# Block-major layout for the stored count tiles, and the turned-tile stores moved from the sync queue to the GpSimd queue

A Trainium2 kernel in raw Bass, reviewed for correctness before it was run.

## The reference

~~~python
import numpy as np
import jax
import jax.numpy as jnp
def _softmax(x, axis=-1):
    return jax.nn.softmax(x, axis=axis)
def _gelu(x):
    return jax.nn.gelu(x, approximate=True)
def _silu(x):
    return jax.nn.silu(x)
def _sigmoid(x):
    return jax.nn.sigmoid(x)
def _layernorm(x, axis=-1, eps=1e-05):
    m = jnp.mean(x, axis=axis, keepdims=True)
    v = jnp.var(x, axis=axis, keepdims=True)
    return (x - m) / jnp.sqrt(v + eps)
def _scatter_add(tgt, idx, src, axis=0):
    return tgt.at[idx].add(src)
def _segment_sum(src, seg, n):
    return jax.ops.segment_sum(src, seg, n)
kernel_name = 'mk_gnn_resnorm_d4_gnn_r16_346903'
def setup_inputs(seed: int=0):
    np.random.seed(seed)
    _w = jnp.asarray
    def _rec_inputs():
        import jax
        import jax.numpy as jnp
        _gk = jax.random.key(seed)
        x = -0.000202 + 1 * jax.random.normal(jax.random.fold_in(_gk, 1), (6250, 128), jnp.float32)
        _s = jax.random.randint(jax.random.fold_in(_gk, 2), (50000,), 0, 6250, jnp.int32)
        _d = jax.random.randint(jax.random.fold_in(_gk, 3), (50000,), 0, 6250, jnp.int32)
        _loop = jnp.arange(6250, dtype=jnp.int32)
        src = jnp.concatenate([_s, _d, _loop])
        dst = jnp.concatenate([_d, _s, _loop])
        _o = jnp.argsort(dst, stable=True)
        src = src[_o]
        dst = dst[_o]
        edge_attr_128 = -8.16379e-05 + 0.999858 * jax.random.normal(jax.random.fold_in(_gk, 12), (106250, 128), jnp.float32)
        edge_weight = jax.random.uniform(jax.random.fold_in(_gk, 14), (106250,), jnp.float32, 0.0, 0.999998)
        return (x, src, dst, edge_attr_128, edge_weight)
    x, src, dst, edge_attr_128, edge_weight = _rec_inputs()
    def _L0_gnn_setup():
        import jax, jax.numpy as jnp
        import numpy as np
        N_NODES = 3125
        N_EDGES = 50000
        DIM = 128
        N_LAYERS = 3
        BN_EPS = 1e-05
        def _batchnorm(h, gamma, beta):
            mu = jnp.mean(h, axis=0)
            var = jnp.var(h, axis=0)
            return gamma * (h - mu) * jax.lax.rsqrt(var + BN_EPS) + beta
        key = jax.random.key(seed)
        ks = jax.random.split(key, 12)
        x = jax.random.normal(ks[0], (N_NODES, DIM), dtype=jnp.float32)
        edge_index = jax.random.randint(ks[1], (2, N_EDGES), 0, N_NODES, dtype=jnp.int64)
        W1 = jax.random.normal(ks[2], (N_LAYERS, DIM, DIM), dtype=jnp.float32) * 0.05
        b1 = jnp.zeros((N_LAYERS, DIM), dtype=jnp.float32)
        g1 = jnp.ones((N_LAYERS, DIM), dtype=jnp.float32)
        be1 = jnp.zeros((N_LAYERS, DIM), dtype=jnp.float32)
        W2 = jax.random.normal(ks[3], (N_LAYERS, DIM, DIM), dtype=jnp.float32) * 0.05
        b2 = jnp.zeros((N_LAYERS, DIM), dtype=jnp.float32)
        gbn = jnp.ones((N_LAYERS - 1, DIM), dtype=jnp.float32)
        bbn = jnp.zeros((N_LAYERS - 1, DIM), dtype=jnp.float32)
        return {'x': x, 'edge_index': edge_index, 'W1': W1, 'b1': b1, 'g1': g1, 'be1': be1, 'W2': W2, 'b2': b2, 'gbn': gbn, 'bbn': bbn}
    _L0_gnn_all = _L0_gnn_setup()
    _L0_gnn_in = {k: v for k, v in _L0_gnn_all.items() if k in ('W1', 'b1', 'g1', 'be1', 'W2', 'b2', 'gbn', 'bbn')}
    del _L0_gnn_all
    def _L1_gnn_setup():
        import jax, jax.numpy as jnp
        import numpy as np
        N_NODES = 6250
        DIM = 128
        N_EDGES = 40000
        key = jax.random.key(seed)
        k_x, k_e, k_w1, k_b1, k_w2, k_b2 = jax.random.split(key, 6)
        x = jax.random.normal(k_x, (N_NODES, DIM), dtype=jnp.float32)
        edge_index = jax.random.randint(k_e, (2, N_EDGES), 0, N_NODES, dtype=jnp.int64)
        s = 1.0 / np.sqrt(DIM)
        W1 = jax.random.uniform(k_w1, (DIM, DIM), minval=-s, maxval=s, dtype=jnp.float32)
        b1 = jax.random.uniform(k_b1, (DIM,), minval=-s, maxval=s, dtype=jnp.float32)
        W2 = jax.random.uniform(k_w2, (DIM, DIM), minval=-s, maxval=s, dtype=jnp.float32)
        b2 = jax.random.uniform(k_b2, (DIM,), minval=-s, maxval=s, dtype=jnp.float32)
        return {'x': x, 'edge_index': edge_index, 'W1': W1, 'b1': b1, 'W2': W2, 'b2': b2}
    _L1_gnn_all = _L1_gnn_setup()
    _L1_gnn_in = {k: v for k, v in _L1_gnn_all.items() if k in ('W1', 'b1', 'W2', 'b2')}
    del _L1_gnn_all
    def _L2_gnn_setup():
        import jax, jax.numpy as jnp
        import numpy as np
        N_NODES = 6250
        N_EDGES = 37500
        DIM = 128
        BN_EPS = 1e-05
        key = jax.random.key(seed)
        k = jax.random.split(key, 6)
        x = jax.random.normal(k[0], (N_NODES, DIM), dtype=jnp.float32)
        ei = jax.random.randint(k[1], (2, N_EDGES), 0, N_NODES, dtype=jnp.int64)
        W_l = jax.random.normal(k[2], (DIM, DIM), dtype=jnp.float32) * 0.05
        b_l = jnp.zeros((DIM,), dtype=jnp.float32)
        W_r = jax.random.normal(k[3], (DIM, DIM), dtype=jnp.float32) * 0.05
        gamma = jnp.ones((DIM,), dtype=jnp.float32)
        beta = jnp.zeros((DIM,), dtype=jnp.float32)
        return {'x': x, 'ei': ei, 'W_l': W_l, 'b_l': b_l, 'W_r': W_r, 'gamma': gamma, 'beta': beta}
    _L2_gnn_all = _L2_gnn_setup()
    _L2_gnn_in = {k: v for k, v in _L2_gnn_all.items() if k in ('W_l', 'b_l', 'W_r', 'gamma', 'beta')}
    del _L2_gnn_all
    def _L3_gnn_setup():
        import jax, jax.numpy as jnp
        import numpy as np
        N_NODES = 3125
        N_EDGES = 50000
        D = 128
        EPS = 1e-12
        key = jax.random.key(seed)
        ks = jax.random.split(key, 12)
        s = 1.0 / np.sqrt(D)
        return {'node_features': jax.random.normal(ks[0], (N_NODES, D), jnp.float32), 'edge_features': jax.random.normal(ks[1], (N_EDGES, D), jnp.float32), 'src': jax.random.randint(ks[2], (N_EDGES,), 0, N_NODES, jnp.int32), 'dst': jax.random.randint(ks[3], (N_EDGES,), 0, N_NODES, jnp.int32), 'edge_weight_raw': jax.random.uniform(ks[4], (N_EDGES,), jnp.float32), 'W_pool': jax.random.normal(ks[5], (D, D), jnp.float32) * s, 'b_pool': jnp.zeros((D,), jnp.float32), 'W1_self': jax.random.normal(ks[6], (D, D), jnp.float32) * s, 'W1_neigh': jax.random.normal(ks[7], (D, D), jnp.float32) * s, 'b1': jnp.zeros((D,), jnp.float32), 'W2_self': jax.random.normal(ks[8], (D, D), jnp.float32) * s, 'W2_neigh': jax.random.normal(ks[9], (D, D), jnp.float32) * s, 'b2': jnp.zeros((D,), jnp.float32)}
    _L3_gnn_all = _L3_gnn_setup()
    _L3_gnn_in = {k: v for k, v in _L3_gnn_all.items() if k in ('W_pool', 'b_pool', 'W1_self', 'W1_neigh', 'b1', 'W2_self', 'W2_neigh', 'b2')}
    del _L3_gnn_all
    return {'x': x, 'src': src, 'dst': dst, 'edge_attr_128': edge_attr_128, 'edge_weight': edge_weight, 'L0_gnn_W1': _L0_gnn_in['W1'], 'L0_gnn_b1': _L0_gnn_in['b1'], 'L0_gnn_g1': _L0_gnn_in['g1'], 'L0_gnn_be1': _L0_gnn_in['be1'], 'L0_gnn_W2': _L0_gnn_in['W2'], 'L0_gnn_b2': _L0_gnn_in['b2'], 'L0_gnn_gbn': _L0_gnn_in['gbn'], 'L0_gnn_bbn': _L0_gnn_in['bbn'], 'L1_gnn_W1': _L1_gnn_in['W1'], 'L1_gnn_b1': _L1_gnn_in['b1'], 'L1_gnn_W2': _L1_gnn_in['W2'], 'L1_gnn_b2': _L1_gnn_in['b2'], 'L2_gnn_W_l': _L2_gnn_in['W_l'], 'L2_gnn_b_l': _L2_gnn_in['b_l'], 'L2_gnn_W_r': _L2_gnn_in['W_r'], 'L2_gnn_gamma': _L2_gnn_in['gamma'], 'L2_gnn_beta': _L2_gnn_in['beta'], 'L3_gnn_W_pool': _L3_gnn_in['W_pool'], 'L3_gnn_b_pool': _L3_gnn_in['b_pool'], 'L3_gnn_W1_self': _L3_gnn_in['W1_self'], 'L3_gnn_W1_neigh': _L3_gnn_in['W1_neigh'], 'L3_gnn_b1': _L3_gnn_in['b1'], 'L3_gnn_W2_self': _L3_gnn_in['W2_self'], 'L3_gnn_W2_neigh': _L3_gnn_in['W2_neigh'], 'L3_gnn_b2': _L3_gnn_in['b2']}
def reference(x, src, dst, edge_attr_128, edge_weight, L0_gnn_W1, L0_gnn_b1, L0_gnn_g1, L0_gnn_be1, L0_gnn_W2, L0_gnn_b2, L0_gnn_gbn, L0_gnn_bbn, L1_gnn_W1, L1_gnn_b1, L1_gnn_W2, L1_gnn_b2, L2_gnn_W_l, L2_gnn_b_l, L2_gnn_W_r, L2_gnn_gamma, L2_gnn_beta, L3_gnn_W_pool, L3_gnn_b_pool, L3_gnn_W1_self, L3_gnn_W1_neigh, L3_gnn_b1, L3_gnn_W2_self, L3_gnn_W2_neigh, L3_gnn_b2):
    import jax
    import jax.numpy as jnp
    def _L0_gnn_ref(x, edge_index, W1, b1, g1, be1, W2, b2, gbn, bbn):
        import jax, jax.numpy as jnp
        import numpy as np
        N_NODES = 3125
        N_EDGES = 50000
        DIM = 128
        N_LAYERS = 3
        BN_EPS = 1e-05
        def _batchnorm(h, gamma, beta):
            mu = jnp.mean(h, axis=0)
            var = jnp.var(h, axis=0)
            return gamma * (h - mu) * jax.lax.rsqrt(var + BN_EPS) + beta
        src, dst = (edge_index[0], edge_index[1])
        n = x.shape[0]
        h = x
        for i in range(N_LAYERS):
            agg = jax.ops.segment_sum(h[src], dst, num_segments=n)
            z = h + agg
            z = z @ W1[i] + b1[i]
            z = jax.nn.relu(_batchnorm(z, g1[i], be1[i]))
            z = z @ W2[i] + b2[i]
            if i < N_LAYERS - 1:
                z = jax.nn.relu(_batchnorm(z, gbn[i], bbn[i]))
            h = z
        norm = jnp.linalg.norm(h, axis=-1, keepdims=True)
        return h / jnp.maximum(norm, 1e-12)
    def _L1_gnn_ref(x, edge_index, W1, b1, W2, b2):
        import jax, jax.numpy as jnp
        import numpy as np
        N_NODES = 6250
        DIM = 128
        N_EDGES = 40000
        row, col = (edge_index[0], edge_index[1])
        n = x.shape[0]
        msg = x[col]
        summed = jax.ops.segment_sum(msg, row, num_segments=n)
        deg = jax.ops.segment_sum(jnp.ones((row.shape[0],), x.dtype), row, num_segments=n)
        agg = summed / jnp.maximum(deg, 1.0)[:, None]
        h = jax.nn.relu(agg @ W1.T + b1)
        return h @ W2.T + b2
    def _L2_gnn_ref(x, ei, W_l, b_l, W_r, gamma, beta):
        import jax, jax.numpy as jnp
        import numpy as np
        N_NODES = 6250
        N_EDGES = 37500
        DIM = 128
        BN_EPS = 1e-05
        src, dst = (ei[0], ei[1])
        n = x.shape[0]
        msg_sum = jax.ops.segment_sum(x[src], dst, num_segments=n)
        deg = jax.ops.segment_sum(jnp.ones_like(dst, dtype=x.dtype), dst, num_segments=n)
        agg = msg_sum / jnp.clip(deg, 1.0, None)[:, None]
        h = agg @ W_l.T + b_l + x @ W_r.T
        mu = jnp.mean(h, axis=0)
        var = jnp.mean(jnp.square(h - mu), axis=0)
        hn = (h - mu) * jax.lax.rsqrt(var + BN_EPS) * gamma + beta
        return jax.nn.relu(hn) + x
    def _L3_gnn_ref(node_features, edge_features, src, dst, edge_weight_raw, W_pool, b_pool, W1_self, W1_neigh, b1, W2_self, W2_neigh, b2):
        import jax, jax.numpy as jnp
        import numpy as np
        N_NODES = 3125
        N_EDGES = 50000
        D = 128
        EPS = 1e-12
        N = node_features.shape[0]
        deg = jax.ops.segment_sum(jnp.ones_like(edge_weight_raw), dst, num_segments=N)
        wsum = jax.ops.segment_sum(edge_weight_raw, dst, num_segments=N)
        w = edge_weight_raw / jnp.maximum(wsum, EPS)[dst]
        feat = jax.nn.relu(node_features @ W_pool + b_pool)
        msg = feat[src] * w[:, None]
        neigh = jax.ops.segment_max(msg, dst, num_segments=N)
        neigh = jnp.where(deg[:, None] > 0, neigh, 0.0)
        rst = node_features @ W1_self + neigh @ W1_neigh + b1
        nrm = jnp.linalg.norm(rst, axis=1, keepdims=True)
        rst = rst / jnp.maximum(nrm, EPS)
        h = jax.nn.relu(rst)
        msg2 = h[src] * w[:, None]
        neigh2 = jax.ops.segment_sum(msg2, dst, num_segments=N) / jnp.maximum(deg, 1.0)[:, None]
        out = jax.nn.relu(h @ W2_self + neigh2 @ W2_neigh + b2)
        return out
    edge_index = jnp.stack([src, dst])
    x = _layernorm(x + _L0_gnn_ref(x, edge_index, L0_gnn_W1, L0_gnn_b1, L0_gnn_g1, L0_gnn_be1, L0_gnn_W2, L0_gnn_b2, L0_gnn_gbn, L0_gnn_bbn), axis=-1)
    x = _layernorm(x + _L1_gnn_ref(x, edge_index, L1_gnn_W1, L1_gnn_b1, L1_gnn_W2, L1_gnn_b2), axis=-1)
    x = _layernorm(x + _L2_gnn_ref(x, edge_index, L2_gnn_W_l, L2_gnn_b_l, L2_gnn_W_r, L2_gnn_gamma, L2_gnn_beta), axis=-1)
    x = _layernorm(x + _L3_gnn_ref(x, edge_attr_128, src, dst, edge_weight, L3_gnn_W_pool, L3_gnn_b_pool, L3_gnn_W1_self, L3_gnn_W1_neigh, L3_gnn_b1, L3_gnn_W2_self, L3_gnn_W2_neigh, L3_gnn_b2), axis=-1)
    return x
_drawn_inputs = setup_inputs
def setup_inputs(seed=0):
    import zlib
    import numpy as np
    out = dict(_drawn_inputs(seed))
    spreads = {'L0_gnn_b1': (0.0, 2.0),
     'L0_gnn_g1': (1.0, 0.6),
     'L0_gnn_be1': (0.0, 0.549),
     'L0_gnn_b2': (0.0, 0.34),
     'L0_gnn_gbn': (1.0, 0.569),
     'L0_gnn_bbn': (0.0, 0.665),
     'L2_gnn_b_l': (0.0, 2.0),
     'L2_gnn_gamma': (1.0, 0.2),
     'L2_gnn_beta': (0.0, 0.1),
     'L3_gnn_b_pool': (0.0, 2.0),
     'L3_gnn_b1': (0.0, 2.0),
     'L3_gnn_b2': (0.0, 0.1)}
    factors = {'edge_weight': 38.92,
     'L1_gnn_b1': 3.089,
     'L3_gnn_W_pool': 28.875,
     'L3_gnn_W1_neigh': 8.0,
     'L3_gnn_W2_neigh': 21.384,
     'L3_gnn_W1_self': 8.0}
    for name, (base, spread) in spreads.items():
        noise = np.random.default_rng([zlib.crc32(name.encode()), seed]).standard_normal(out[name].shape)
        drawn = base * np.exp(spread * noise) if base else spread * noise
        out[name] = jnp.asarray(drawn.astype(out[name].dtype))
    for name, factor in factors.items():
        out[name] = (out[name] * factor).astype(out[name].dtype)
    return out
~~~

## The kernel before

This version passed the check below.

Parts that the change does not touch are left out, as marked.

~~~python
import numpy as np
from contextlib import ExitStack
import concourse.bass as bass
from concourse import mybir
N = 6250
E = 106250
D = 128
GT = 8
G = 2 * -(-E // (2 * 128 * GT))
T = G * GT
EP = T * 128
GE = GT * 128
W = 128
NR = N + 150
BLK = 625
NBLK = N // BLK
TN = 125
TPB = BLK // TN
BIG = 3.0e38
CHUNK = -(-N // (G // 2))
CPIECE = 1 << 22
CROW = 32000
CJ = 640
SUBJ = 5
NSUB = 10
NPAN = 4
HALF = 375
TW = SUBJ * BLK
KEYW = 8192.0
SPARE_GAP = 32
KRW = GE + 256
NWP = 2
DONE_AT = tuple(11 + 21 * (c // 2) + 11 * (c % 2) for c in range(NBLK - 1)) + (G,)
PART_AT = {DONE_AT[c] + 2 + d: c * NBLK + d for c in range(NBLK - 1) for d in range(NBLK)}
ZPARTS = 5
ZBUILT = 7
ND = 5
NTILE = N // TN
BPT = TN // ND
BPC = BLK // ND
HOTW = 256
HOT_SIZES = (4, 4, 4, 4, 4, 4, 1)
NHOT = len(HOT_SIZES)
HOT_AT = {0: 0, 1: 1, 3: 2, 4: 3, 6: 4, 7: 5, 9: 6}
HOT_RING = 4
WIN = 128
ZEROS_AT = {"dense1": (1,) * 10, "taken1": 5, "dense2": (0,) * 10}
NCAST = 3
ON_DVE = (1, 3, 6, 8)
HALO = 63
HL = T // 2
HWIDE = HL + 2 * HALO
LANE = -(-HL // 3)
SHARES_FROM = 6
SHARES_TURN = SHARES_FROM + HL // GT
FAR = 1000.0
BN_EPS = 1e-5
NORM_EPS = 1e-12
def build_program(nc, a, out):
    F32, I32, BF16 = mybir.dt.float32, mybir.dt.int32, mybir.dt.bfloat16
    ALU, ACT, AX = mybir.AluOpType, mybir.ActivationFunctionType, mybir.AxisListType
    ctx = ExitStack()
    with ctx:
        def sb(name, shape, dt=F32):
            return ctx.enter_context(nc.sbuf_tensor(name, shape, dt))
        def sem(name):
            return ctx.enter_context(nc.semaphore(name))
        table = nc.dram_tensor("table", [NR, D], F32).ap()
        start_penalty = nc.dram_tensor("start_penalty", [G, GE], F32).ap()
        counts = nc.dram_tensor("counts", [NTILE, 128, N], BF16).ap()
        turned = nc.dram_tensor("turned", [NBLK, 128, NBLK * TW], BF16).ap()
        shares = nc.dram_tensor("shares", [NBLK + 1, CPIECE], F32).ap()
        shares_flat = shares.rearrange("c (e o) -> (c e) o", o=1)
        blank = nc.dram_tensor("blank", [128, 6400], F32).ap()
        degree_rows = nc.dram_tensor("degree_rows", [2, N], F32).ap()
        F32R = mybir.dt.float32r
        def sb_with(name, shape, also, dt=F32R):
            at = -(-nc.sbuf_base // 32) * 32
            tile = sb(name, *shape)
            return tile, nc.alloc_sbuf_tensor_at(also, [128, tile.shape[1] * 4 // 4], dt, offset=at)
        X, CX = sb_with("X", ([128, N],), "CX")
        HH_at = -(-nc.sbuf_base // 32) * 32
        HH, XH = sb_with("HH", ([128, 6400],), "XH")
        AA = sb("AA", [128, 6400])
        BB, CB = sb_with("BB", ([128, 6400],), "CB")
        H, A, B = HH[:, 0:N + W], AA[:, 0:N + W], BB[:, 0:N]
        DEG, XL = sb_with("DEG", ([128, 6400],), "XL")
        WS = H
        PAN = sb("PAN", [128, 6400])
        gbuf = [PAN[:, b * GT * D:(b + 1) * GT * D].rearrange("p (k f) -> p k f", k=GT) for b in range(2)]
        sel = [PAN[:, (2 + b) * GT * W:(3 + b) * GT * W].rearrange("p (k f) -> p k f", k=GT) for b in range(2)]
        panel = [PAN[:, :].bitcast(BF16)[:, u * SUBJ * CJ:u * SUBJ * CJ + TW] for u in range(NPAN)]
        x_at = HH_at - 4 * N - (-4 * N) % 32
        XR = nc.alloc_sbuf_tensor_at("XR", [128, NTILE * (3 * D + 1)], BF16, offset=x_at)
        x_wide = XR[:, :].rearrange("p (j w) -> p j w", w=3 * D + 1)
        x_parts = x_wide[:, :, 0:3 * D].rearrange("p j (q f) -> p j q f", q=3)
        tail = HH[:, 3376:6400]
        block_q, block_p = (tail[0:BPC, k * NBLK * WIN:(k + 1) * NBLK * WIN].rearrange("p (c e) -> p c e", c=NBLK)
                            for k in range(2))
        agg_rows = [tail[0:TN, 2 * NBLK * WIN + k * D:2 * NBLK * WIN + (k + 1) * D] for k in range(2)]
        win = [PAN[0:BPC, k * 2560:(k + 1) * 2560].bitcast(I32).rearrange("p (c e o) -> p c e o", c=NBLK, o=2)
               for k in range(2)]
        win_to = [PAN[0:BPC, k * 2560:(k + 1) * 2560].bitcast(I32).rearrange("p (c e) -> p c e", c=NBLK)
                  for k in range(2)]
        count_tile = [w.rearrange("p (j d) -> p j d", d=TN) for w in
                      (BB[0:TN, 0:TW].bitcast(BF16), BB[0:TN, 3200:3200 + TW].bitcast(BF16))]
        stage = [w.rearrange("p (s f) -> p s f", s=NBLK) for w in
                 (PAN[0:TN, 0:TW].bitcast(BF16), PAN[0:TN, 3200:3200 + TW].bitcast(BF16))]
        XP2F, CP = sb_with("XP2", ([128, 3200],), "CP")
        hot = XP2F[:, :].bitcast(BF16).rearrange("p (r k w) -> p r k w", r=HOT_RING, k=4)
        halves = [w[:, :].rearrange("p (j f) -> p j f", f=D) for w in (XH, XL)]
        SSB = sb("SSB", [128, 2 * BLK])
        SS = [SSB[:, b * BLK:(b + 1) * BLK] for b in range(2)]
        ST = [sb(f"ST{b}", [128, TPB, D]) for b in range(2)]
        src_i = sb("src_i", [128, T + 2 * GT], I32)
        dst_f = sb("dst_f", [128, T])
        src_f = sb("src_f", [128, T + 2 * GT])
        flag_i = sb("flag_i", [1, 1], I32)
        keyloc = sb("keyloc", [128, T + GT])
        ew = sb("ew", [128, T + GT])
        is_end = sb("is_end", [128, T], BF16)
        idx_slot = [sb(f"idx_slot{b}", [128, GT], I32) for b in range(2)]
        col_slot = [sb(f"col_slot{b}", [128, GT]) for b in range(2)]
        ident = sb("ident", [128, 128])
        iota = sb("iota", [128, W])
        ones = sb("ones", [128, 128])
        base_i = sb("base_i", [1, G], I32)
        zneed_i = sb("zneed_i", [1, 1], I32)
        iota_h = sb("iota_h", [128, 2 * WIN], BF16)
        first_f = sb("first_f", [128, 4, NBLK])
        first_i = sb("first_i", [128, 2, NBLK], I32)
        ident_h = sb("ident_h", [128, 128], BF16)
        ident_r = sb("ident_r", [128, 128], F32R)
        ones_h = sb("ones_h", [128, 128], BF16)
        spare = sb("spare", [128, T])
        firsts = sb("firsts", [128, T], BF16)
        rin = sb("rin", [128, N // TN])
# ... lines 138 to 202 left out
        wpanel = [w.rearrange("p (j d) -> p j d", j=SUBJ)
                  for w in (XP2F[:, :], PAN[:, 3200:6400])]
        lo_spare, lo_gap, hi_gap = (tail[:, k * T:(k + 1) * T] for k in range(3))
        PS = ctx.enter_context(nc.psum_tensor("PS", [128, 4096], F32))
        blk_ps = [PS[:, 1024 * b:1024 * b + BLK] for b in range(2)]
# ... lines 208 to 247 left out
        xp_ready = sem("xp_ready")
        panel_in = [sem(f"panel_in{u}") for u in range(NPAN)]
        panel_used = sem("panel_used")
        panel_summed = sem("panel_summed")
        turned_out = [sem(f"turned_out{u}") for u in range(2)]
        tile_out = [sem(f"tile_out{u}") for u in range(2)]
        first_row = sem("first_row")
        x_in = sem("x_in")
# ... lines 256 to 259 left out
        keys_full = sem("keys_full")
        keys_kept = sem("keys_kept")
        hot_ready = sem("hot_ready")
        hot_full = sem("hot_full")
        hot_kept = sem("hot_kept")
        turns_full = sem("turns_full")
        turns_kept = sem("turns_kept")
        agg_made = sem("agg_made")
        agg_kept = sem("agg_kept")
# ... lines 269 to 271 left out
        tile_kept = sem("tile_kept")
        spare_ready = sem("spare_ready")
        rin_ready = sem("rin_ready")
        rin_out = sem("rin_out")
# ... lines 276 to 378 left out
        def pool_gather(pool, source):
            for g in range(G):
                if g > 1:
                    pool.wait_ge(rows_weighed, g - 1)
                for k in range(GT):
                    t = g * GT + k
                    nc.gpsimd.indirect_dma_start(
                        out=gbuf[g % 2][:, k, :], out_offset=None, in_=source,
                        in_offset=bass.IndirectOffsetOnAxis(ap=src_i[:, t:t + 1], axis=0),
                    ).then_inc(gathered[g % 2], 16)
        def piece(of, c):
            return of[bass.ds(c, 1), 0:128 * CROW].rearrange("a (p f) -> (a p) f", p=128)
        def cast_done(v):
            m, s = divmod(v, NSUB)
            if s in ON_DVE:
                return cast_dve, m * len(ON_DVE) + ON_DVE.index(s) + 1
            return cast_act, m * (NSUB - len(ON_DVE)) + s - sum(d < s for d in ON_DVE) + 1
        def cast_slot(v):
            if v % NCAST == 2:
                return CP[0:TN, 0:TW]
            return (CB if v >= 3 * NBLK * NSUB else CX)[0:TN, (v % NCAST) * TW:(v % NCAST + 1) * TW]
        def cast_tile(v):
            return cast_slot(v).rearrange("p (j d) -> p j d", j=SUBJ)
        def cast_to(v):
            return cast_slot(v).rearrange("p (j t f) -> p j t f", j=SUBJ, t=TPB)
        def cast_source(v):
            n, u = 1 + v // (NBLK * NSUB), v % (NBLK * NSUB)
            if n == 3:
                return panel[u % NPAN][0:TN, :].rearrange("p (j t f) -> p j t f", j=SUBJ, t=TPB)
            return panel[u % NPAN][0:TN, :].rearrange("p (t j f) -> p j t f", j=SUBJ, t=TPB)
        def sums_at(c, s):
            return (sums_rest[:, c - 1, s * SUBJ:(s + 1) * SUBJ] if c else sums_first[:, s * SUBJ:(s + 1) * SUBJ])
        def cast_may_start(eng, v):
            n, u = 1 + v // (NBLK * NSUB), v % (NBLK * NSUB)
            eng.wait_ge(panel_in[u % NPAN], 16 * (NBLK * NSUB // NPAN * (n - 1) + u // NPAN + 1))
            if v >= NCAST:
                eng.wait_ge(panel_used, NPAN + NBLK * NSUB + v - NCAST + 1)
        def act_casts(act, n, c, subs):
            for s in subs:
                if s in ON_DVE:
                    continue
                v = ((n - 1) * NBLK + c) * NSUB + s
                cast_may_start(act, v)
                if n == 2:
                    for j in range(SUBJ):
                        last = nc.scalar.activation(cast_to(v)[:, j, :, :], cast_source(v)[:, j, :, :], ACT.Copy,
                                                    accum_out=sums_at(c, s)[:, j:j + 1])
                else:
                    last = nc.scalar.activation(cast_to(v), cast_source(v), ACT.Copy)
                last.then_inc(cast_act, 1)
        def dve_casts(dve, n, c, subs):
            for s in subs:
                if s not in ON_DVE:
                    continue
                v = ((n - 1) * NBLK + c) * NSUB + s
                cast_may_start(dve, v)
                nc.vector.tensor_copy(cast_to(v), cast_source(v)).then_inc(cast_dve, 1)
                if n == 2:
                    nc.vector.tensor_reduce(out=sums_at(c, s), in_=cast_source(v), axis=AX.XY, op=ALU.add
                                            ).then_inc(panel_summed, 1)
        def sp_cast_panels(sp, n):
            for u in range(NBLK * NSUB):
                v = (n - 1) * NBLK * NSUB + u
                last = v - NPAN
                if last < 0:
                    sp.wait_ge(panel_used, NBLK * NSUB + v + 1)
                elif last // (NBLK * NSUB) == 1 and last % NSUB in ON_DVE:
                    sp.wait_ge(panel_summed, cast_done(last)[1] - len(ON_DVE) * NBLK)
                else:
                    sp.wait_ge(*cast_done(last))
                c, s = divmod(u, NSUB)
                if n == 3:
                    sp.dma_start(panel[u % NPAN][0:TN, :], turned[c, 0:TN, s * TW:(s + 1) * TW]
                                 ).then_inc(panel_in[u % NPAN], 16)
                else:
                    sp.dma_start(panel[u % NPAN][0:TN, :].rearrange("p (t f) -> p t f", t=TPB),
                                 counts[c * TPB:(c + 1) * TPB, 0:TN, s * BLK:(s + 1) * BLK].rearrange("t p f -> p t f")
                                 ).then_inc(panel_in[u % NPAN], 16)
        def hot_slot(t, m):
            return (t * NHOT + m) % HOT_RING, hot_ps[(t * NHOT + m) % 2]
        def pe_build(pe):
            def turn_keys(c):
                pe.wait_ge(keys_made, 2 if c else 1)
                if c:
                    pe.wait_ge(keys_kept, c)
                nc.tensor.transpose(keys_ps[0], block_q[:, c, :], ident[0:BPC, 0:BPC])
                nc.tensor.transpose(keys_ps[1], block_p[:, c, :], ident[0:BPC, 0:BPC]).then_inc(keys_full, 1)
            def bundle(t, m):
                g = t * NHOT + m
                ring, to = hot_slot(t, m)
                pe.wait_ge(hot_ready, g + 1)
                if g > 1:
                    pe.wait_ge(hot_kept, g - 1)
                for k in range(HOT_SIZES[m]):
                    last = nc.tensor.matmul(to[:, k, 0:ND * NTILE], hot[:, ring, k, 0:TN],
                                            hot[:, ring, k, 128:128 + ND * NTILE], start=True, stop=True)
                last.then_inc(hot_full, 1)
            def sums_and_turns(t, s):
                if s == 0:
                    pe.wait_ge(hot_kept, NHOT * (t + 1))
                    if t:
                        pe.wait_ge(agg_kept, t)
                if t == 0:
                    pe.wait_ge(xp_ready, s + 1)
                n = t * NSUB + s
                if n > 1:
                    pe.wait_ge(turns_kept, n - 1)
                for k in range(SUBJ):
                    j = s * SUBJ + k
                    nc.tensor.matmul(agg_wide, count_tile[t % 2][:, j, :], x_wide[0:TN, j, :], start=(j == 0),
                                     stop=False)
                    last = nc.tensor.transpose(turn_ps[n % 2][0:TN, k, 0:TN], count_tile[t % 2][:, j, :],
                                               ident_h[0:TN, 0:TN])
                last.then_inc(turns_full, 1)
                if s == NSUB - 1:
                    nc.tensor.matmul(agg_ps3, ident_h[0:TN, 0:TN], x_wide[0:TN, t, 0:3 * D],
                                     start=False, stop=True).then_inc(agg_made, 1)
            def turn_rows(t):
                pe.wait_ge(agg_kept, t + 1)
                if t > 1:
                    pe.wait_ge(tile_kept, t - 1)
                elif t:
                    pe.wait_ge(agg_cols, t)
                else:
                    pe.wait_ge(keys_kept, NBLK)
                nc.tensor.transpose(turned_ps, agg_rows[t % 2], ident[0:TN, 0:TN]).then_inc(agg_turned, 1)
            def linear(t):
                pe.wait_ge(agg_cols, min(t + 2, NTILE))
                if t:
                    pe.wait_ge(tile_kept, t)
                nc.tensor.matmul(tile_ps, wt["L0_W1_0"], A[:, t * TN:(t + 1) * TN], start=True, stop=True
                                 ).then_inc(tile_full, 1)
            turn_keys(0)
            pe.wait_ge(loaded, 16 * 3)
            for t in range(NTILE + 4):
                if t == 2:
                    for c in range(1, NBLK):
                        turn_keys(c)
                for s in range(NSUB):
                    if t < NTILE and s in HOT_AT:
                        bundle(t, HOT_AT[s])
                    if 0 <= t - 1 < NTILE:
                        sums_and_turns(t - 1, s)
                    if s == 3 and 0 <= t - 2 < NTILE:
                        turn_rows(t - 2)
# ... lines 524 to 645 left out
                if c + 2 < NBLK:
                    block(c + 2)
                if 0 < c < NSUB - 1:
                    act_casts(act, m + 1, 0, (c + 1,))
        def act_build(act):
            def keep_keys(c):
                act.wait_ge(keys_full, c + 1)
                nc.scalar.activation(q_cols(c), keys_ps[0], ACT.Copy)
                nc.scalar.activation(p_cols(c), keys_ps[1], ACT.Copy).then_inc(keys_kept, 1)
            def keep_bundle(t, m):
                g = t * NHOT + m
                act.wait_ge(hot_full, g + 1)
                if m == 0 and t > 1:
                    act.wait_ge(agg_made, t - 1)
                    act.wait_ge(tile_out[t % 2], 16 * (t // 2))
                n, first = HOT_SIZES[m], 4 * m
                nc.scalar.activation(
                    count_tile[t % 2].rearrange("p j (k d) -> p k j d", d=ND)[:, first:first + n, :, :],
                    hot_slot(t, m)[1][:, 0:n, 0:ND * NTILE].rearrange("p k (j d) -> p k j d", d=ND), ACT.Copy
                ).then_inc(hot_kept, 1)
            def keep_turns(t, s):
                n = t * NSUB + s
                act.wait_ge(turns_full, n + 1)
                if s == 0 and t > 1:
                    act.wait_ge(turned_out[t % 2], 16 * (t // 2))
                nc.scalar.activation(stage[t % 2][:, s, :].rearrange("p (k n) -> p k n", k=SUBJ),
                                     turn_ps[n % 2][0:TN, :, 0:TN], ACT.Copy).then_inc(turns_kept, 1)
            def keep_columns(t):
                act.wait_ge(agg_turned, t + 1)
                nc.scalar.activation(A[:, t * TN:(t + 1) * TN], turned_ps, ACT.Copy).then_inc(agg_cols, 1)
            def keep_linear(t):
                act.wait_ge(tile_full, t + 1)
                nc.scalar.activation(A[:, t * TN:(t + 1) * TN], tile_ps, ACT.Identity, bias=vec["L0_b1_0"]
                                     ).then_inc(tile_kept, 1)
            keep_keys(0)
            act.wait_ge(loaded, 16 * 3)
            for t in range(NTILE + 4):
                if t == 2:
                    for c in range(1, NBLK):
                        keep_keys(c)
                for s in range(NSUB):
                    if t < NTILE and s in HOT_AT:
                        keep_bundle(t, HOT_AT[s])
                    if 0 <= t - 1 < NTILE:
                        keep_turns(t - 1, s)
                    if s == 4 and 0 <= t - 2 < NTILE:
                        keep_columns(t - 2)
                    if s == 8 and 0 <= t - 3 < NTILE:
                        keep_linear(t - 3)
            act.sem_inc(lin_src, NBLK)
            act.sem_inc(lin_taken, NBLK)
            act.sem_inc(dense_taken, NBLK)
            act.sem_inc(panel_used, NBLK * NSUB)
        def act_build_rest(act):
            act.wait_ge(blank_built, 16 * ZBUILT * 10)
            act.wait_ge(blank_out, 16)
            act.sem_inc(shares_blank, ZBUILT)
        def sp_build(sp, late_loads):
            late_loads()
            sp.dma_start(blank.rearrange("p (m f) -> p m f", m=8),
                         SSB[:, 0:800].unsqueeze(1).to_broadcast([128, 8, 800])).then_inc(blank_out, 16)
            zeros = SSB[:, 0:800].unsqueeze(1).to_broadcast([128, 4, 800])
            def blank_part(c, r):
                sp.dma_start(piece(shares, c)[:, r * 3200:(r + 1) * 3200].rearrange("p (m f) -> p m f", m=4),
                             zeros).then_inc(blank_built, 16)
            def store_tile(t):
                sp.wait_ge(hot_kept, NHOT * (t + 1))
                sp.dma_start(counts[t, 0:TN, :], count_tile[t % 2].rearrange("p j d -> p (j d)")
                             ).then_inc(tile_out[t % 2], 16)
            def store_turned(t):
                sp.wait_ge(turns_kept, NSUB * (t + 1))
                sp.dma_start(turned[:, 0:TN, t * BLK:(t + 1) * BLK].rearrange("s p f -> p s f"), stage[t % 2]
                             ).then_inc(turned_out[t % 2], 16)
            sp.wait_ge(pen_out, 32)
            for dst, src in ((half_dst, a["dst_half"]), (half_src, a["src_half"]), (half_w, a["ew_half"])):
                sp.dma_start(dst, src).then_inc(halves_in, 16)
            blanks = 0
            for t in range(NTILE + 1):
                if t < NTILE:
                    store_tile(t)
                if t:
                    store_turned(t - 1)
                while blanks < min(10 * ZBUILT, (t + 1) * 10 * ZBUILT // NTILE):
                    blank_part(*divmod(blanks, 10))
                    blanks += 1
        def pool_build(pool):
            pairs = a["pairs"].rearrange("o (e k) -> (o e) k", k=2)
            def window(k, c):
                nc.gpsimd.indirect_dma_start(
                    out=win_to[k][:, c, :], out_offset=None, in_=pairs,
                    in_offset=bass.IndirectOffsetOnAxis(ap=first_i[0:BPC, k, c:c + 1], axis=0)).then_inc(win_rest[k] if c else win_first[k], 16)
            pool.wait_ge(first_at, 1)
            window(0, 0)
            window(0, 1)
            pool.wait_ge(first_at, 2)
            window(1, 0)
            for c in range(2, NBLK):
                window(0, c)
            pool.wait_ge(first_at, 3)
            for c in range(1, NBLK):
                window(1, c)
            pool.wait_ge(keys_kept, NBLK)
            nc.gpsimd.iota(lo_spare, pattern=[[128 * SPARE_GAP, T]], base=0, channel_multiplier=SPARE_GAP,
                           allow_small_or_imprecise_dtypes=True).then_inc(spare_ready, 1)
        def pool_shares(pool):
            need = pool.value_load(zneed_i[0:1, 0:1], min_val=1, max_val=NBLK)
            pool.wait_ge(share_ready, 1)
            pool.wait_ge(shares_blank, need)
            pool.value_load(zneed_i[0:1, 0:1], min_val=1, max_val=NBLK)
            begun = 0
            for half in range(2):
                if half:
                    for b in range(3):
                        pool.wait_ge(shares_out[b], 16 * ((begun - b + 2) // 3))
                    pool.wait_ge(shares_blank, NBLK)
                for r in range(LANE):
                    for q in range(3):
                        t = half * HL + q * LANE + r
                        if q * LANE + r >= HL:
                            continue
                        if begun > 2:
                            pool.wait_ge(shares_out[begun % 3], 16 * (begun // 3))
                        nc.gpsimd.indirect_dma_start(
                            out=shares_flat, out_offset=bass.IndirectOffsetOnAxis(ap=share_at[:, t:t + 1], axis=0),
                            in_=share[:, t:t + 1], in_offset=None).then_inc(shares_out[begun % 3], 16)
                        begun += 1
        places = [0]
        def placed_after(dve, ins):
            places[0] += 1
            ins.then_inc(place_chain, 1)
            dve.wait_ge(place_chain, places[0])
        def divided(dve, tmp, of, by, shift):
            tmp_i = tmp[2].bitcast(I32)
            placed_after(dve, nc.vector.tensor_scalar(tmp_i, of, 1.0 / by, shift, ALU.mult, ALU.subtract))
            placed_after(dve, nc.vector.tensor_copy(tmp[0], tmp_i))
            placed_after(dve, nc.vector.scalar_tensor_tensor(out=tmp[1], in0=tmp[0], scalar=-float(by), in1=of,
                                                     op0=ALU.mult, op1=ALU.add))
            placed_after(dve, nc.vector.scalar_tensor_tensor(out=tmp[0], in0=tmp[1], scalar=float(by), in1=tmp[0],
                                                     op0=ALU.is_ge, op1=ALU.add))
            placed_after(dve, nc.vector.scalar_tensor_tensor(out=tmp[1], in0=tmp[0], scalar=-float(by), in1=of,
                                                     op0=ALU.mult, op1=ALU.add))
        def dve_half_weights(dve, h):
            def step(n, ins):
                ins.then_inc(half_chain, 1)
                dve.wait_ge(half_chain, 7 * h + n)
            here = slice(h * HWIDE, (h + 1) * HWIDE)
            rest, but_last = slice(h * HWIDE + 1, (h + 1) * HWIDE), slice(h * HWIDE, (h + 1) * HWIDE - 1)
            end = slice((h + 1) * HWIDE - 1, (h + 1) * HWIDE)
            same_as, before_it, behind_it = (half_tmp[:, 0:HWIDE], half_tmp[:, HWIDE:2 * HWIDE],
                                             half_key[:, HWIDE:2 * HWIDE])
            nc.vector.memset(same_as[:, 0:1], 0.0)
            step(1, nc.vector.tensor_tensor(out=same_as[:, 1:HWIDE], in0=half_dst[:, rest], in1=half_dst[:, but_last],
                                            op=ALU.is_equal))
            nc.vector.tensor_tensor_scan(before_it, same_as, half_w[:, here], zero_c[:, :], ALU.mult, ALU.add)
            nc.vector.tensor_tensor_scan(behind_it[:, HWIDE - 2::-1], same_as[:, HWIDE - 1:0:-1],
                                         half_w[:, but_last][:, ::-1], half_w[:, end], ALU.mult, ALU.add)
            step(2, nc.vector.tensor_copy(behind_it[:, HWIDE - 1:HWIDE], half_w[:, end]))
            nc.vector.tensor_copy(same_as[:, 0:1], half_dst[:, h * HWIDE:h * HWIDE + 1])
            step(3, nc.vector.tensor_tensor(out=before_it, in0=before_it, in1=behind_it, op=ALU.add))
            nc.vector.tensor_scalar(half_key[:, here], half_dst[:, here], same_as[:, 0:1], KEYW, ALU.subtract, ALU.mult)
            step(4, nc.vector.tensor_tensor(out=before_it, in0=before_it, in1=half_w[:, here], op=ALU.subtract))
            nc.vector.tensor_tensor(out=half_key[:, here], in0=half_key[:, here], in1=half_src[:, here], op=ALU.add)
            step(5, nc.vector.tensor_scalar(before_it, before_it, NORM_EPS, None, ALU.max))
            step(6, nc.vector.reciprocal(before_it, before_it))
            step(7, nc.vector.tensor_tensor(out=half_w[:, here], in0=half_w[:, here], in1=before_it, op=ALU.mult))
        def dve_share_columns(dve, h, q, n):
            for k in range(n):
                lo = q + (h * HWIDE + k)
                last = nc.vector.scalar_tensor_tensor(
                    out=share_junk[:, k * 128:k * 128 + 2 * HALO + 1], in0=half_key[:, bass.ds(lo, 2 * HALO + 1)],
                    scalar=half_key[:, bass.ds(lo + HALO, 1)], in1=half_w[:, bass.ds(lo, 2 * HALO + 1)],
                    op0=ALU.is_equal, op1=ALU.mult, accum_out=share[:, bass.ds(q + (h * HL + k), 1)])
            return last
        def dve_share_places(dve):
# ... lines 820 to 822 left out
            temps = [wide(XP2F[:, j * T:(j + 1) * T]) for j in range(3)]
            spare_at = wide(lo_spare)
            divided(dve, temps, inner(half_dst), BLK, 0.4992)
            placed_after(dve, nc.vector.tensor_copy(hi_at, temps[0]))
# ... lines 827 to 854 left out
        def dve_build(dve):
# ... lines 856 to 930 left out
            for s in range(3, 6):
                split_x(s)
            dve.wait_ge(keys_kept, 1)
            shares_made = [0]
            for t in range(NTILE + 4):
                for m in range(NHOT):
                    if t < NTILE:
                        if m == 0 and t % TPB == 0 and t:
                            dve.wait_ge(keys_kept, t // TPB + 1)
                        bundle(t, m)
                    if t == 0 and m < 4:
# ... lines 942 to 955 left out
                    if t == NTILE and m == 3:
                        dve.wait_ge(hot_full, NHOT * NTILE)
                        dve.wait_ge(spare_ready, 1)
                        dve_share_places(dve)
                        dve.wait_ge(half_chain, 2 * 7 + T // GT)
# ... lines 961 to 1046 left out
        def dve_mean(dve):
            def mean(i, b):
                dve.wait_ge(panel_used, NPAN + NBLK * NSUB * 3 + i * (2 * NSUB) + (b + 1) * NSUB)
                for h, (lo, w) in enumerate(((0, HALF), (HALF, BLK - HALF))):
                    at = bass.ds(i * (2 * BLK) + (b * BLK + lo), w)
# ... lines 1052 to 1061 left out
        def dve_in_mean(dve):
            for c in range(NBLK):
                if c + 1 < NBLK:
                    dve_casts(dve, 4, c + 1, range(0, 2))
                if c == 0:
                    dve.wait_ge(rin_spread, 16)
                dve.wait_ge(panel_used, NPAN + NBLK * NSUB * 4 + (c + 1) * NSUB)
                degree_mean(dve, c)
                if c + 1 < NBLK:
# ... lines 1071 to 1126 left out
        def mean_step(pe, k):
# ... lines 1128 to 1137 left out
            if k >= 3:
                pe.wait_ge(lin_taken, 7 * NBLK + min(k, NBLK - 1) + 3)
                pe_back(pe, 1, k - 3)
        def steps_between(pe, step, stage):
            def between(s):
                for k in range(6) if s == 0 else range(s + 5, min(s + 6, NBLK + 3)):
                    step(pe, k)
                if s == NSUB - 1:
                    if stage:
                        pe.wait_ge(y_kept, NBLK)
                    else:
# ... lines 1149 to 1370 left out
        LAST = 2 * (NBLK - 1)
# ... lines 1372 to 1529 left out
        def dve_last(dve):
# ... lines 1531 to 1536 left out
            def select_ends(g):
                nc.vector.tensor_tensor(
                    out=sel[0][:, :, :], in0=iota[:, :].unsqueeze(1).to_broadcast([128, GT, W]),
                    in1=keyloc[:, g * GT:(g + 1) * GT].unsqueeze(2).to_broadcast([128, GT, W]),
                    op=ALU.is_equal).then_inc(sel_ready, 1)
            def place(g):
                base = dve.value_load(base_i[0:1, g:g + 1], min_val=0, max_val=N)
                dve.wait_ge(summed, g + 3)
                dve.wait_ge(placed, g + 2)
                nc.vector.tensor_tensor(out=A[:, bass.ds(base, W)], in0=A[:, bass.ds(base, W)],
                                        in1=agg_ps[0], op=ALU.add).then_inc(placed, 1)
            def take_part(u, h):
# ... lines 1549 to 1915 left out
        def pool_general(pool, n, source):
            slots = pool.alloc_register(f"general_slots{n}")
            pool.reg_mov(slots, 3 * T * n + 3)
            with pool.Fori(0, T // 2) as i:
                for b in range(2):
                    pool.wait_ge(general_slots, pool.snap(slots, min_val=3, max_val=21 * T))
                    pool.reg_add(slots, slots, 3)
                    nc.gpsimd.indirect_dma_start(
                        out=gbuf[b][:, 0, :], out_offset=None, in_=source,
                        in_offset=bass.IndirectOffsetOnAxis(ap=idx_slot[b][:, 0:1], axis=0),
                    ).then_inc(gathered[b], 16)
        def pe_general(pe, n):
# ... lines 1928 to 1979 left out
        def _(sp):
# ... lines 1981 to 1990 left out
            def usual(sp):
# ... lines 1992 to 1994 left out
                for u in range(2):
                    sp.wait_ge(tile_out[u], 16 * NTILE // 2)
                    sp.wait_ge(turned_out[u], 16 * NTILE // 2)
                for n in range(1, 5):
                    sp_cast_panels(sp, n)
# ... lines 2000 to 2009 left out
            either(sp, lambda: usual(sp), lambda: general(sp))
        @block.gpsimd
        def _(pool):
            nc.gpsimd.memset(ident[:, :], 1.0).then_inc(const_ready, 1)
            nc.gpsimd.iota(iota[:, :], pattern=[[1, W]], base=0, channel_multiplier=0,
                           allow_small_or_imprecise_dtypes=True).then_inc(const_ready, 1)
            nc.gpsimd.iota(first_f[:, 0, :], pattern=[[BLK, NBLK]], base=0, channel_multiplier=ND,
                           allow_small_or_imprecise_dtypes=True).then_inc(const_ready, 1)
            nc.gpsimd.iota(iota_f[:, :], pattern=[[1, 2 * WIN]], base=0, channel_multiplier=0,
                           allow_small_or_imprecise_dtypes=True).then_inc(const_ready, 1)
            nc.gpsimd.iota(limits[:, :], pattern=[[BLK, NBLK]], base=BLK, channel_multiplier=0,
                           allow_small_or_imprecise_dtypes=True).then_inc(const_ready, 1)
            pool.wait_ge(const_ready, 5)
            nc.gpsimd.affine_select(out=ident[:, :], in_=ident[:, :], compare_op=ALU.is_equal, fill=0.0, base=0,
                                    pattern=[[-1, 128]], channel_multiplier=1).then_inc(const_ready, 1)
            load_flag(pool)
            either(pool, lambda: pool_build(pool), lambda: pool_general(pool, 0, a["x"]))
# ... lines 2027 to 2103 left out
        def _(dve):
# ... lines 2105 to 2108 left out
            dve.sem_inc(rev_kept, 1)
            dve.sem_inc(panel_used, NPAN)
            nc.vector.memset(SSB[:, :], 0.0)
            nc.vector.memset(ones_h[:, :], 1.0)
# ... lines 2113 to 2317 left out
WEIGHTS = {
# ... lines 2319 to 2326 left out
VECTORS = {
# ... lines 2328 to 2333 left out
def kernel(**inputs):
# ... lines 2335 to 2381 left out
    handles = {n: nc.dram_tensor(f"in_{n}", v.shape, mybir.dt.from_np(v.dtype), kind="ExternalInput").ap()
               for n, v in arrays.items()}
    out = nc.dram_tensor("out", (N, D), mybir.dt.float32, kind="ExternalOutput").ap()
# ... lines 2385 to 2387 left out
~~~

## The change

The count matrix in DRAM is laid out as `[NBLK, NSUB, 128, TW]`, so that each panel the later layers fetch is one contiguous 6250-byte run per partition instead of five short ones. `store_tile` scatters each finished tile into that order while the matrix is built. The stores of the transposed tiles move from the sync engine to GpSimd, which is otherwise idle during the build. A count store then no longer queues behind a wait for the transposes. The spare-place iota is fitted between those stores, at the point where the key columns are known to be finished.

~~~diff
--- before.py
+++ after.py
@@ -66,9 +66,9 @@
         def sem(name):
             return ctx.enter_context(nc.semaphore(name))
         table = nc.dram_tensor("table", [NR, D], F32).ap()
         start_penalty = nc.dram_tensor("start_penalty", [G, GE], F32).ap()
-        counts = nc.dram_tensor("counts", [NTILE, 128, N], BF16).ap()
+        counts = nc.dram_tensor("counts", [NBLK, NSUB, 128, TW], BF16).ap()
         turned = nc.dram_tensor("turned", [NBLK, 128, NBLK * TW], BF16).ap()
         shares = nc.dram_tensor("shares", [NBLK + 1, CPIECE], F32).ap()
         shares_flat = shares.rearrange("c (e o) -> (c e) o", o=1)
         blank = nc.dram_tensor("blank", [128, 6400], F32).ap()
@@ -450,11 +450,9 @@
                 if n == 3:
                     sp.dma_start(panel[u % NPAN][0:TN, :], turned[c, 0:TN, s * TW:(s + 1) * TW]
                                  ).then_inc(panel_in[u % NPAN], 16)
                 else:
-                    sp.dma_start(panel[u % NPAN][0:TN, :].rearrange("p (t f) -> p t f", t=TPB),
-                                 counts[c * TPB:(c + 1) * TPB, 0:TN, s * BLK:(s + 1) * BLK].rearrange("t p f -> p t f")
-                                 ).then_inc(panel_in[u % NPAN], 16)
+                    sp.dma_start(panel[u % NPAN][0:TN, :], counts[c, s, 0:TN, :]).then_inc(panel_in[u % NPAN], 16)
         def hot_slot(t, m):
             return (t * NHOT + m) % HOT_RING, hot_ps[(t * NHOT + m) % 2]
         def pe_build(pe):
             def turn_keys(c):
@@ -709,23 +707,17 @@
                 sp.dma_start(piece(shares, c)[:, r * 3200:(r + 1) * 3200].rearrange("p (m f) -> p m f", m=4),
                              zeros).then_inc(blank_built, 16)
             def store_tile(t):
                 sp.wait_ge(hot_kept, NHOT * (t + 1))
-                sp.dma_start(counts[t, 0:TN, :], count_tile[t % 2].rearrange("p j d -> p (j d)")
-                             ).then_inc(tile_out[t % 2], 16)
-            def store_turned(t):
-                sp.wait_ge(turns_kept, NSUB * (t + 1))
-                sp.dma_start(turned[:, 0:TN, t * BLK:(t + 1) * BLK].rearrange("s p f -> p s f"), stage[t % 2]
-                             ).then_inc(turned_out[t % 2], 16)
+                at = t % TPB * BLK
+                sp.dma_start(counts[t // TPB, :, 0:TN, at:at + BLK].rearrange("s p f -> p s f"),
+                             count_tile[t % 2].rearrange("p (s k) d -> p s (k d)", s=NSUB)).then_inc(tile_out[t % 2], 16)
             sp.wait_ge(pen_out, 32)
             for dst, src in ((half_dst, a["dst_half"]), (half_src, a["src_half"]), (half_w, a["ew_half"])):
                 sp.dma_start(dst, src).then_inc(halves_in, 16)
             blanks = 0
-            for t in range(NTILE + 1):
-                if t < NTILE:
-                    store_tile(t)
-                if t:
-                    store_turned(t - 1)
+            for t in range(NTILE):
+                store_tile(t)
                 while blanks < min(10 * ZBUILT, (t + 1) * 10 * ZBUILT // NTILE):
                     blank_part(*divmod(blanks, 10))
                     blanks += 1
         def pool_build(pool):
@@ -733,8 +725,11 @@
             def window(k, c):
                 nc.gpsimd.indirect_dma_start(
                     out=win_to[k][:, c, :], out_offset=None, in_=pairs,
                     in_offset=bass.IndirectOffsetOnAxis(ap=first_i[0:BPC, k, c:c + 1], axis=0)).then_inc(win_rest[k] if c else win_first[k], 16)
+            def spare_places():
+                nc.gpsimd.iota(lo_spare, pattern=[[128 * SPARE_GAP, T]], base=0, channel_multiplier=SPARE_GAP,
+                               allow_small_or_imprecise_dtypes=True).then_inc(spare_ready, 1)
             pool.wait_ge(first_at, 1)
             window(0, 0)
             window(0, 1)
             pool.wait_ge(first_at, 2)
@@ -743,11 +738,15 @@
                 window(0, c)
             pool.wait_ge(first_at, 3)
             for c in range(1, NBLK):
                 window(1, c)
-            pool.wait_ge(keys_kept, NBLK)
-            nc.gpsimd.iota(lo_spare, pattern=[[128 * SPARE_GAP, T]], base=0, channel_multiplier=SPARE_GAP,
-                           allow_small_or_imprecise_dtypes=True).then_inc(spare_ready, 1)
+            for t in range(NTILE):
+                if t == 3:
+                    pool.wait_ge(keys_kept, NBLK)
+                    spare_places()
+                pool.wait_ge(turns_kept, NSUB * (t + 1))
+                pool.dma_start(turned[:, 0:TN, t * BLK:(t + 1) * BLK].rearrange("s p f -> p s f"), stage[t % 2]
+                               ).then_inc(turned_out[t % 2], 16)
         def pool_shares(pool):
             need = pool.value_load(zneed_i[0:1, 0:1], min_val=1, max_val=NBLK)
             pool.wait_ge(share_ready, 1)
             pool.wait_ge(shares_blank, need)
~~~

## The check

The check is the build for the chip, then a run in the instruction-level simulator with its race detector on. The run must end, and the outputs must be finite and agree with the reference within bounds. The ways it can end:

A. it passes
B. a data race: two accesses to the same memory (SBUF, PSUM or DRAM) that nothing orders, a PSUM bank conflict among them
C. a semaphore race: a wait that different increments can meet, or an increment or clear that is not ordered with a wait and can change what the wait sees
D. deadlock or hang: instructions wait on each other for ever, whether the build finds the cycle, the simulator stops, or the run times out
E. NaN or inf turns up in an output or on the way
F. wrong values: finite, but they differ from the reference by more than the check allows
G. a read of memory that was never written or still holds another tile's data, or an access out of bounds
H. the build refuses the kernel: no space, an operand or instruction that the hardware rules do not allow, or a check of the builder such as low-precision accumulation
I. the chip stops the program with an error

## The review, before the run

**Layout of `counts`.** The constants are NTILE=50, TPB=5, BLK=625, SUBJ=5, TN=125, NSUB=10 and TW=3125.
- The source `"p (s k) d -> p s (k d)"` splits 50 columns of 125 into 10 runs of 625. `k` and `d` are adjacent, so the merge is legal and the shape is [125, 10, 625].
- The destination `counts[t // TPB, :, 0:TN, at:at + BLK]` gives [10, 125, 625], rearranged to [125, 10, 625]. `at` is (t % 5)·625, at most 2500, and 2500+625 = 3125 = TW.
- Element (c, s, p, t'·625 + j·125 + d) is what the old load put at panel column (t', f). `cast_source` still reads `"p (t j f)"` for n = 1, 2 and 4, so the values match. The n = 3 branch reads `turned`, whose layout is unchanged.
- All (c, s, t') are written for partitions 0–124, and only those are read. There is no uninitialised read.
- Neighbouring tiles write interleaved, disjoint pieces. The old `turned` store already had this footprint, so the race detector handles it.

**`stage`: ACT writes, the GpSimd DMA reads.** `pool.wait_ge(turns_kept, NSUB * (t + 1))` orders the ten ACT copies of tile t before the store. `keep_turns` waits `turned_out[t % 2]` for `16 * (t // 2)` before it overwrites the buffer. For t=2 that is 16, which only tile 0 can have supplied. Tile 2's store needs turns_kept ≥ 30, which comes after that wait, so increments of one semaphore never overlap. Each semaphore ends at 25·16 = 400, the value sync waits for in `usual` before it writes `panel` over `stage` or reads `turned`.

**`count_tile`.** `store_tile` still waits `hot_kept`, and `keep_bundle` still waits `tile_out`. Sync may run further ahead, but tile t+2 needs ACT copies that followed tile t's `tile_out`.

**Deadlock.** This is the serious suspicion, because GpSimd now blocks in program order.
- ACT first needs tile 0's store at its trip t=3.
- GpSimd reaches that store after its windows, which need `first_at` 3. Those windows were already needed for `keys_made` 2, which PE awaits at the start of trip 2, before any `turned_out` wait.
- At GpSimd t=3 the wait `keys_kept ≥ 10` is met by the `keep_keys` calls at ACT trip 2, which precede the copies of tile 1. GpSimd has already waited for tile 2, so this adds no cycle.
- DVE waits `spare_ready` only at t=NTILE, long after.
- `pool_shares` belongs to a later stage. Its `share_ready` comes from DVE, and nothing shown in the build waits on it.

**`lo_spare`.** It covers tail columns 0–831 and overlaps `block_q`. PE's last key transpose precedes `keys_kept` = 10, as before. `agg_rows` starts at 2560, clear of it.

**`win` against `stage` in PAN.** The window DMAs are issued in the same order, and the path from DVE's reads to the first ACT copy is untouched.

**Issuing GpSimd DMAs.** The store is a plain bf16 copy with a contiguous last dim of 1250 bytes, with no cast and no transpose. It makes about 1250 descriptors a side, and at most two stores are in flight. The 20 window gathers already put about 2500 rows on this queue. The Trainium skill's page "DMA: Bandwidth & Descriptors" says completion is not ordered by queue; here every dependence goes through a full count of 16.

**Numerics.** Nothing changes; the same bytes are moved.

**Least trust.** The sync code in `usual` between the build and the `tile_out`/`turned_out` waits is not shown. Sync used to know there that ACT had finished all turns, and a DMA relying on that silently would now race. The rest of the GpSimd program after `pool_build`, which now starts late, is the second such place.

A 86%, B 4%, C 1%, D 4%, E 0.5%, F 1%, G 0.5%, H 2.5%, I 0.5%

Forecast: A

## The result

The version passed the check. It also gave the right result on a Trainium2 chip.

## Which parts matter

Each of these was run through the same check:

- the change without its part at lines 454 to 456 (from `sp.dma_start(panel[u % NPAN][0:TN, :].rearrange("p (t f) -> p t f", t=`) of the kernel before: was refused by the build ("IndexError: slice (Some(0), Some(125), None) for dimension 1 is out of range [0, 10] for [10, 10, 128, 3125] /   line 1972, in either: usual() /   line 2011, in <lambda>: either(sp, lambda: usual(sp), lambda: general(sp))")
- the change without its part at lines 713 to 718 (from `sp.dma_start(counts[t, 0:TN, :], count_tile[t % 2].rearrange("p j d ->`) of the kernel before: was refused by the build ("IndexError: slice (Some(0), Some(125), None) for dimension 1 is out of range [0, 10] for [10, 10, 128, 3125] /   line 2012, in <lambda>: either(sp, lambda: usual(sp), lambda: general(sp)) /   line 1994, in usual: sp_build(sp, late_loads)")
- the change without its part at lines 747 to 749 (from `pool.wait_ge(keys_kept, NBLK)`) of the kernel before: deadlocked ("DeadlockException: Deadlock detected! / simulate(): machine quiescent with 49 timeline(s) still parked — deadlock: /   core 0 I-14971: parked on SemWait { wait: SyncWait { sync_type: semaphore, id: 137, ant_name: Some("hot_full"), wait_mode: sem_ge_imm, wait_value: Some(24), wait_reg: None }, receive_overhead_ns: 7 }")

## Why

The change has two halves, and each rests on its own argument.

**Layout.** The new store and the new load must agree on one order. `count_tile` has 50 columns of 125. The view `"p (s k) d -> p s (k d)"` cuts them into ten runs of 625, giving [125, 10, 625]. The destination slice `counts[t // TPB, :, 0:TN, at:at + BLK]` has the same shape after its rearrange. With `at = t % TPB * BLK`, the largest offset is 2500, and 2500 + 625 is exactly TW. So a panel row holds five tiles of 625 each, tile by tile, which is what `"p (t j f) -> p j t f"` in `cast_source` already assumes.

The three uses of `counts` must change together. The runs with the load or the store left as before were refused by the build with the IndexError on `[10, 10, 128, 3125]`. A slip that keeps the shapes could pass the build and would give wrong values (not run).

**The `stage` handoff.** ACT writes `stage[t % 2]` and GpSimd now stores it. `pool.wait_ge(turns_kept, NSUB * (t + 1))` makes each store follow the ten copies of its tile. In the other direction, `keep_turns` waits `turned_out[t % 2]` for `16 * (t // 2)` before its first copy of tiles 2 and up. A wait of `NSUB * t` would let the store read a buffer still being filled (not run).

**The run without the GpSimd loop.** There nothing printed increments `turned_out`. On ACT, at trip t=3 and s=0, `keep_bundle(3, 0)` comes first and brings `hot_kept` to 22. Next comes `keep_turns(2, 0)`, which waits for 16 on `turned_out[0]`. ACT parks there with `turns_kept` at 20.

On PE, trip 3 runs `bundle(3, 0)`, `sums_and_turns(2, 0)`, `bundle(3, 1)` and `sums_and_turns(2, 1)`. There is no bundle at s=2, so `sums_and_turns(2, 2)` is next, and it needs `turns_kept` 21. PE stops with `hot_full` at 23. The printed waiter on `hot_full` 24 fits this count. It is a downstream victim, and the message does not name its engine. So the moved stores are what free ACT.

**No new cycle.** GpSimd's only added `wait_ge` calls inside the loop are on `turns_kept` and, at t == 3, `keys_kept`. By then GpSimd has waited for 30 turns. On ACT, the copies of tile 2 come in trip 3, after the `keep_keys` calls at the start of trip 2. The `keys_kept` wait is therefore already met when it is reached. In the printed DVE code, `spare_ready` is waited for only at `t == NTILE`.

**The iota's target.** `lo_spare` is tail columns 0 to 831 and overlaps `block_q`, which PE's key transposes read. The order is PE's transpose, then ACT's `keys_kept`, then the iota. Moving the iota to the head of `pool_build` without its wait would break that (not run). `agg_rows` starts at column 2560 and is clear of it.

**After the build.** Sync no longer issues the turned stores, but it still waits `tile_out[u]` and `turned_out[u]` for `16 * NTILE // 2`, which is 400, the full count of 25 stores each. After those waits it calls `sp_cast_panels`, which loads panels over `stage` from `counts` or, for n = 3, from `turned`.

**Not settled.** No run removed a single wait, so the need for each one is argued from code. Whether the change made the kernel faster is not shown. The DVE `bundle` code and the lines that call the rest of GpSimd's program after `pool_build` are left out of the print. The pass says only that the check found no fault there.

## On a chip

The Trainium skill's page "DMA: Bandwidth & Descriptors" says DMAs on one queue are not ordered in completion, so here every dependence on a moved store goes through a full semaphore count. The printed code does this for the moved stores, and the chip run gave the right result. What the move does to run time, with descriptors now written by GpSimd, is not shown.

## The review in hindsight

The forecast was right. The step that decided it was taking deadlock as "the serious suspicion, because GpSimd now blocks in program order" and counting it through. ACT first needs tile 0's store at its trip t=3, and by the review's account everything GpSimd waits for before that store comes earlier. By count, the run without the GpSimd loop stops at just that dependence, with `hot_full` left at 23.

The layout argument also held, down to the offset 2500 + 625 = TW.

One step was thinner than it read. "The old `turned` store already had this footprint, so the race detector handles it" is an inference from a similar store, and only the pass confirmed it. The review's point on the `keys_kept` wait at t == 3 was right: ACT's program order shows it is already met after 30 turns, so that wait adds no cycle.

## What to carry to other kernels

When stores move from one engine's queue to another, find the first wait that needs each store, then list everything the new engine must get past before it issues that store. In the run with the moved stores missing, the printed waiter was on a different semaphore from the one left without a producer, so count back from the printed value to the first parked engine. When a DRAM scratch layout changes, follow one element through store view, slice and load view. Here the build caught the rank change, because the old slice ran past a dimension of ten, but an order that keeps the shapes needs that trace.
